# A change to a kernel

A Trainium2 kernel in Tile. Each change is traced through the code before it is run; then its result is given, and at the end why.

## The kernel

This version passes the check below. Lines that stand in the diff are not repeated here, as marked.

~~~python
import math
from contextlib import ExitStack
import concourse.bass as bass
import concourse.tile as tile
from concourse import mybir
from concourse.masks import make_identity
from concourse._compat import with_exitstack
F32 = mybir.dt.float32
AF = mybir.ActivationFunctionType
ALU = mybir.AluOpType
AX = mybir.AxisListType
P = 128
EPS = 1e-5
# ... lines 14 to 23 stand in the diff
    tc: tile.TileContext,
    x: bass.AP,
    norm_w: bass.AP,
    wa_t: bass.AP,
    wv_t: bass.AP,
    wo_t: bass.AP,
    rw_t: bass.AP,
    r_bias: bass.AP,
    gu_t: bass.AP,
    gu_bias: bass.AP,
    dn_t: bass.AP,
    dn_bias: bass.AP,
    c_in: bass.AP,
    w_mod: bass.AP,
    out: bass.AP,
):
    nc = tc.nc
# ... lines 41 to 87 stand in the diff
    nc.scalar.dma_start(rb_sb, r_bias.to_broadcast([P, E]))
    gub_sb = const.tile([P, E, 2 * IC], F32, name="gub_sb")
    nc.scalar.dma_start(gub_sb, gu_bias.rearrange("p (e j) -> p e j", e=E))
    dnb_sb = const.tile([E, D], F32, name="dnb_sb")
    nc.scalar.dma_start(dnb_sb, dn_bias)
    gu_sb = const.tile([P, E, 2 * I], F32, name="gu_sb")
    nc.scalar.dma_start(gu_sb, gu_t.rearrange("p (e j) -> p e j", e=E))
    dn_sb = const.tile([P, E * IC, D], F32, name="dn_sb")
# ... lines 96 to 428 stand in the diff
    from concourse.bass_utils import run_bass_kernel_spmd
    a = {n: np.asarray(v) for n, v in inputs.items()}
    E, I2, D = a["L0_ffn_gate_up_proj"].shape
# ... lines 432 to 438 stand in the diff
        "r_bias": a["L0_ffn_router_bias"].reshape(1, E),
        "gu_t": a["L0_ffn_gate_up_proj"].transpose(2, 0, 1).reshape(D, E * I2),
        "gu_bias": a["L0_ffn_gate_up_proj_bias"].reshape(E * I2 // 128, 128).T,
        "dn_t": a["L0_ffn_down_proj"].transpose(0, 2, 1),
        "dn_bias": a["L0_ffn_down_proj_bias"],
        "c": a["L0_c"],
        "w_mod": a["L0_wmod"],
    }
    nc = bacc.Bacc("TRN2", target_bir_lowering=False, num_devices=1)
    arrays, args = {}, []
    for name, v in laid.items():
        v = np.ascontiguousarray(v)
        arrays[f"in_{name}_dram"] = v
        args.append(
            nc.dram_tensor(f"in_{name}_dram", v.shape, mybir.dt.from_np(v.dtype), kind="ExternalInput").ap()
        )
    args.append(
        nc.dram_tensor("out_0_dram", laid["x"].shape, F32, kind="ExternalOutput").ap()
    )
    with tile.TileContext(nc) as tc:
        adaln_block_kernel(tc, *args)
    r = run_bass_kernel_spmd(nc, [arrays], core_ids=[0])
    return r.results[0]["out_0_dram"]
~~~

## The check

Each version is built for the chip and then run in the instruction-level simulator with its race detector on. The run must end, and the outputs must be finite and agree with the reference within bounds. A version can fail by a data race, a semaphore race, a deadlock, NaN or inf, wrong values, a read of memory that it has not written, or a refusal by the build. The simulator fills memory that was never written with NaN and refuses most reads of bytes that still belong to an earlier tile. Tile gives a tile its slot at its first write; tiles of one tag take their slots in the order in which the code first writes them, while other ready work may be reordered; a deadlock over slots is found when the kernel is built. The race detector takes semaphore waits and drains, with what follows from them, as order. Queue order serves between TensorE's matmuls and transposes, except in the row-tile case below; on another engine it does not order a compute instruction's write after an earlier compute instruction's read, whatever the distance. It also counts as data races, when nothing orders them, two engines on one PSUM bank and 32-partition quadrant, reads included; two matmuls from different row tiles of one tiling mode into one bank and quadrant; and two Pool instructions in which different Q7 cores both read or both write the same 16 partitions, the cores being counted from each operand's start partition. A wait on an engine's compute instruction covers its earlier compute instructions. Most reads of SBUF or PSUM bytes last written under another tensor's name are refused, padding included.

## Change 1, to the kernel above

~~~diff
--- before.py
+++ after.py
@@ -14,10 +14,7 @@
 ALPHA = 1.702
 LIMIT = 7.0
 TOP_K = 4
-SIG_MAX = 1.0 / (1.0 + math.exp(-ALPHA * LIMIT))
-def chain(*gens):
-    for g in gens:
-        yield from g
+SILU_MAX = ALPHA * LIMIT / (1.0 + math.exp(-ALPHA * LIMIT))
 @with_exitstack
 def adaln_block_kernel(
     ctx: ExitStack,
@@ -41,47 +38,54 @@
     B, T, D = x.shape
     H, M = 8, 16
     J = M + 1
-    NG = H * M
-    TT = P // B
-    NT = T // TT
-    KT = 4
-    NS = NT // KT
     E = rw_t.shape[1]
     I = dn_t.shape[1]
     IC = I // P
-    NW = KT * P
-    CHUNKS = [(0, 27), (27, 27), (54, 26), (80, 26), (106, 22)]
+    TQ = P // B
+    NCH = T // (2 * TQ)
+    CW = 2 * P
+    NP = NCH * TQ
+    NS = NCH // 2
+    NW = 2 * CW
+    GP = 2
+    GW = GP * B
+    NG = TQ // GP
     const = ctx.enter_context(tc.tile_pool(name="const", bufs=1))
-    sc_p = ctx.enter_context(tc.tile_pool(name="sc", bufs=2))
-    tile_p = ctx.enter_context(tc.tile_pool(name="tok", bufs=2))
-    scan_p = ctx.enter_context(tc.tile_pool(name="scan", bufs=3))
-    ffn_p = ctx.enter_context(tc.tile_pool(name="ffn", bufs=3))
+    xs_p = ctx.enter_context(tc.tile_pool(name="xs", bufs=9))
+    tok = ctx.enter_context(tc.tile_pool(name="tok", bufs=2))
+    lg_p = ctx.enter_context(tc.tile_pool(name="lg", bufs=3))
+    et_p = ctx.enter_context(tc.tile_pool(name="et", bufs=2))
+    scan_p = ctx.enter_context(tc.tile_pool(name="scan", bufs=2))
+    ffn_p = ctx.enter_context(tc.tile_pool(name="ffn", bufs=2))
     small = ctx.enter_context(tc.tile_pool(name="small", bufs=2))
+    dram = ctx.enter_context(tc.tile_pool(name="dram", bufs=2, space=bass.MemoryType.DRAM))
     PS = bass.MemoryType.PSUM
-    ps_gate = ctx.enter_context(tc.tile_pool(name="ps_gate", bufs=2, space=PS))
-    ps_gu = ctx.enter_context(tc.tile_pool(name="ps_gu", bufs=3, space=PS))
-    ps_dn = ctx.enter_context(tc.tile_pool(name="ps_dn", bufs=1, space=PS))
+    ps_s = ctx.enter_context(tc.tile_pool(name="ps_s", bufs=2, space=PS))
+    ps_mm = ctx.enter_context(tc.tile_pool(name="ps_mm", bufs=2, space=PS))
+    ps_gt = ctx.enter_context(tc.tile_pool(name="ps_gt", bufs=2, space=PS))
     ps_misc = ctx.enter_context(tc.tile_pool(name="ps_misc", bufs=2, space=PS))
     def misc_psum(name):
         return ps_misc.tile([P, 512], F32, tag="misc", name=name)
     c_sb = const.tile([B, D], F32, name="c_sb")
     nc.sync.dma_start(c_sb, c_in)
-    wmod_sb = const.tile([P, 6 * D], F32, name="wmod_sb")
+    wmod_sb = ffn_p.tile([P, 6 * D], F32, tag="wB", name="wmod_sb", bufs=1)
     nc.scalar.dma_start(wmod_sb, w_mod)
-    x_sb = const.tile([P, NT, D], F32, name="x_sb")
+    xs = {}
     def load_x(c):
-        nc.sync.dma_start(x_sb[:, c, :], x[:, c * TT : (c + 1) * TT, :])
-    for c in range(KT):
-        load_x(c)
-    wav = const.tile([P, NG * J + D], F32, name="wav")
-    nc.scalar.dma_start(wav[:, : NG * J], wa_t)
-    nc.scalar.dma_start(wav[:, NG * J :], wv_t)
+        xs[c] = xs_p.tile([P, 2, D], F32, tag="x", name=f"x{c}")
+        src = x.rearrange("b (c q k) d -> c k q b d", q=TQ, k=2)
+        for k in range(2):
+            nc.sync.dma_start(xs[c][:, k, :], src[c, k])
+    load_x(0)
+    load_x(1)
     nw_sb = const.tile([P, 1], F32, name="nw_sb")
     nc.sync.dma_start(nw_sb, norm_w)
+    wav = const.tile([P, (J + 1) * P], F32, name="wav")
+    nc.scalar.dma_start(wav[:, : J * P], wa_t)
+    nc.scalar.dma_start(wav[:, J * P :], wv_t)
+    load_x(2)
     wo_sb = const.tile([P, D], F32, name="wo_sb")
     nc.sync.dma_start(wo_sb, wo_t)
-    for c in range(KT, NT):
-        load_x(c)
     rw_sb = const.tile([P, E], F32, name="rw_sb")
     nc.scalar.dma_start(rw_sb, rw_t)
     rb_sb = const.tile([P, E], F32, name="rb_sb")
@@ -96,333 +100,467 @@
     nc.scalar.dma_start(dn_sb, dn_t.rearrange("e (ic p) d -> p (e ic) d", p=P))
     ident = const.tile([P, P], F32, name="ident")
     make_identity(nc, ident)
-    eps_sb = const.tile([P, 1], F32, name="eps_sb")
-    nc.gpsimd.memset(eps_sb, EPS)
-    state0 = const.tile([H * B, M], F32, name="state0")
+    same = const.tile([P, P], F32, name="same")
+    nc.gpsimd.memset(same, 1.0)
+    same3 = same.rearrange("p (h k) -> p h k", k=M)
+    nc.gpsimd.affine_select(
+        out=same3, in_=same3, compare_op=ALU.is_ge, fill=0.0, base=0,
+        pattern=[[-M, H], [0, M]], channel_multiplier=1,
+    )
+    nc.gpsimd.affine_select(
+        out=same3, in_=same3, compare_op=ALU.is_ge, fill=0.0, base=M - 1,
+        pattern=[[M, H], [0, M]], channel_multiplier=-1,
+    )
+    head = const.tile([H, P], F32, name="head")
+    nc.gpsimd.memset(head, 1.0)
+    head3 = head.rearrange("p (h k) -> p h k", k=M)
+    nc.gpsimd.affine_select(
+        out=head3, in_=head3, compare_op=ALU.is_equal, fill=0.0, base=0,
+        pattern=[[-1, H], [0, M]], channel_multiplier=1,
+    )
+    state0 = const.tile([P, B], F32, name="state0")
     nc.gpsimd.memset(state0, 0.0)
+    mhalf = const.tile([P, 2], F32, name="mhalf")
+    nc.gpsimd.memset(mhalf, -0.5)
     lower = const.tile([P, E, E], F32, name="lower")
     nc.gpsimd.memset(lower, 1.0)
     nc.gpsimd.affine_select(
         out=lower, in_=lower, compare_op=ALU.is_gt, fill=0.0, base=0,
         pattern=[[1, E], [-1, E]], channel_multiplier=0,
     )
+    mod = const.tile([P, 6, D], F32, name="mod")
+    def modulation():
+        sil = small.tile([B, D], F32, tag="sil", name="sil", bufs=1)
+        nc.scalar.activation(sil, c_sb, AF.Silu)
+        psil = misc_psum("psil")
+        nc.tensor.transpose(psil[:, :B], sil, ident[:B, :B])
+        silT = tok.tile([P, TQ, B], F32, tag="hn", name="silT")
+        nc.vector.tensor_copy(silT, psil[:, :B].unsqueeze(1).to_broadcast([P, TQ, B]))
+        for half in range(2):
+            pmod = misc_psum(f"pmod{half}")
+            nc.tensor.matmul(
+                pmod[:, : 3 * D],
+                silT.rearrange("p t b -> p (t b)"),
+                wmod_sb[:, half * 3 * D : (half + 1) * 3 * D],
+                start=True, stop=True,
+            )
+            m3 = mod[:, 3 * half : 3 * half + 3, :]
+            nc.scalar.copy(m3.rearrange("p a d -> p (a d)"), pmod[:, : 3 * D])
+            nc.vector.tensor_scalar(m3[:, 1, :], m3[:, 1, :], 1.0, None, ALU.add)
+            sgn = tok.tile([P, D], F32, tag="sgn", name=f"sgn{half}", bufs=1)
+            nc.vector.tensor_scalar(sgn, m3[:, 2, :], 0.0, 2.0, ALU.is_ge, ALU.mult)
+            mag = tok.tile([P, D], F32, tag="mag", name=f"mag{half}", bufs=1)
+            nc.vector.scalar_tensor_tensor(mag, m3[:, 2, :], -1.0, m3[:, 2, :], ALU.mult, ALU.max)
+            nc.vector.tensor_scalar(mag, mag, 0.25, None, ALU.max)
+            nc.vector.scalar_tensor_tensor(m3[:, 2, :], sgn, -1.0, mag, ALU.add, ALU.mult)
     ub1_sb = const.tile([P, E, IC], F32, name="ub1_sb")
-    nc.vector.tensor_scalar(ub1_sb, gub_sb[:, :, IC:], 1.0, None, ALU.add)
-    sig_c = const.tile([B, D], F32, name="sig_c")
-    nc.scalar.activation(sig_c, c_sb, AF.Sigmoid)
-    sil = const.tile([B, D], F32, name="sil")
-    nc.vector.tensor_tensor(sil, c_sb, sig_c, ALU.mult)
-    psil = misc_psum("psil")
-    nc.tensor.transpose(psil[:, :B], sil, ident[:B, :B])
-    silT = const.tile([P, B, TT], F32, name="silT")
-    nc.vector.tensor_copy(silT, psil[:, :B].unsqueeze(2).to_broadcast([P, B, TT]))
-    mod = const.tile([P, 6, D], F32, name="mod")
-    for half in range(2):
-        pmod = misc_psum(f"pmod{half}")
-        nc.tensor.matmul(
-            pmod[:, : 3 * D],
-            silT.rearrange("p b t -> p (b t)"),
-            wmod_sb[:, half * 3 * D : (half + 1) * 3 * D],
-            start=True, stop=True,
-        )
-        m3 = mod[:, 3 * half : 3 * half + 3, :]
-        nc.scalar.copy(m3.rearrange("p a d -> p (a d)"), pmod[:, : 3 * D])
-        nc.vector.tensor_scalar(m3[:, 1, :], m3[:, 1, :], 1.0, None, ALU.add)
-        sgn = const.tile([P, D], F32, name=f"sgn{half}")
-        nc.vector.tensor_scalar(sgn, m3[:, 2, :], 0.0, 2.0, ALU.is_ge, ALU.mult)
-        mag = const.tile([P, D], F32, name=f"mag{half}")
-        nc.vector.scalar_tensor_tensor(mag, m3[:, 2, :], -1.0, m3[:, 2, :], ALU.mult, ALU.max)
-        nc.vector.tensor_scalar(mag, mag, 0.25, None, ALU.max)
-        nc.vector.scalar_tensor_tensor(m3[:, 2, :], sgn, -1.0, mag, ALU.add, ALU.mult)
+    gb_sb = const.tile([P, E, IC], F32, name="gb_sb")
+    def biases():
+        nc.vector.tensor_scalar(ub1_sb, gub_sb[:, :, IC:], 1.0, None, ALU.add)
+        nc.vector.tensor_scalar(gb_sb, gub_sb[:, :, :IC], ALPHA, None, ALU.mult)
     def mod_row(i):
-        return mod[:, i, :].unsqueeze(1).to_broadcast([P, KT, D])
-    def layernorm(dst, src, scale_i, shift_i, tag):
-        mv = small.tile([P, KT, 2], F32, tag="mv" + tag, name="mv" + tag)
-        for k in range(KT):
+        return mod[:, i, :].unsqueeze(1).to_broadcast([P, 2, D])
+    todo = {}
+    def at(slot, fn, *args, o=5):
+        todo.setdefault((slot, o), []).append((fn, args))
+    def ln_stats(d, src, tag):
+        d["mv"] = small.tile([P, 2, 2], F32, tag="mv" + tag, name="mv" + tag)
+        for k in range(2):
             st = small.tile([P, 6], F32, tag="st" + tag, name="st" + tag)
             nc.vector.bn_stats(st, src[:, k, :])
-            nc.vector.bn_aggr(mv[:, k, :], st)
-        yield
-        rstd = small.tile([P, KT], F32, tag="rstd" + tag, name="rstd" + tag)
-        nc.scalar.activation(rstd, mv[:, :, 1], AF.Sqrt, bias=eps_sb)
-        yield
-        nc.vector.reciprocal(rstd, rstd)
-        for k in range(KT):
-            nc.vector.tensor_scalar(
-                dst[:, k, :], src[:, k, :], mv[:, k, 0:1], rstd[:, k : k + 1],
-                ALU.subtract, ALU.mult,
-            )
-        nc.vector.tensor_tensor(dst, dst, mod_row(scale_i), ALU.mult)
-        nc.vector.tensor_tensor(dst, dst, mod_row(shift_i), ALU.add)
-    h_tiles = {}
-    g_tiles = {}
-    y_tiles = {}
-    r_tiles = {}
-    f_tiles = {}
-    def ln1(s):
-        h = sc_p.tile([P, KT, D], F32, tag="h", name=f"h{s}", bufs=3)
-        yield from layernorm(h, x_sb[:, s * KT : (s + 1) * KT, :], 1, 0, "a")
-        yield
-        ms = small.tile([P, KT], F32, tag="ms", name=f"ms{s}")
-        for k in range(KT):
-            sq = tile_p.tile([P, D], F32, tag="sq", name=f"sq{s}_{k}")
-            nc.scalar.activation(sq, h[:, k, :], AF.Square, accum_out=ms[:, k : k + 1])
-        rr = small.tile([P, KT], F32, tag="rr", name=f"rr{s}", bufs=3)
-        nc.scalar.activation(rr, ms, AF.Sqrt, bias=eps_sb, scale=1.0 / D)
-        yield
-        nc.vector.reciprocal(rr, rr)
-        h_tiles[s] = (h, rr)
-        yield
-    def gates(c):
-        h, rr = h_tiles[c // KT]
-        k = c % KT
-        hn = tile_p.tile([P, D], F32, tag="hn", name=f"hn{c}")
-        nc.scalar.activation(hn, h[:, k, :], AF.Copy, scale=rr[:, k : k + 1])
+            nc.vector.bn_aggr(d["mv"][:, k, :], st)
+        rs = small.tile([P, 2], F32, tag="rs" + tag, name="rs" + tag)
+        nc.gpsimd.tensor_scalar(rs, d["mv"][:, :, 1], EPS, None, ALU.add)
+        nc.gpsimd.tensor_tensor(rs, rs, mhalf, ALU.pow)
+        d["rs"] = rs
+    def ln_apply(d, dst, src, tag):
+        nm = small.tile([P, 2], F32, tag="nm" + tag, name="nm" + tag)
+        nc.vector.scalar_tensor_tensor(
+            nm, d["mv"][:, :, 0], -1.0, d["rs"], ALU.mult, ALU.mult
+        )
+        for k in range(2):
+            nc.scalar.activation(
+                dst[:, k, :], src[:, k, :], AF.Identity,
+                bias=nm[:, k : k + 1], scale=d["rs"][:, k : k + 1],
+            )
+    def ln_mod(dst, scale_i, shift_i):
+        nc.gpsimd.tensor_tensor(dst, dst, mod_row(scale_i), ALU.mult)
+        nc.gpsimd.tensor_tensor(dst, dst, mod_row(shift_i), ALU.add)
+    G = {}
+    def g_ln(c):
+        G[c] = g = {}
+        ln_stats(g, xs[c], "a")
+    def g_h(c):
+        g = G[c]
+        g["h"] = tok.tile([P, 2, D], F32, tag="h", name=f"h{c}")
+        ln_apply(g, g["h"], xs[c], "a")
+    def g_mod(c):
+        ln_mod(G[c]["h"], 1, 0)
+    def g_sq(c):
+        g = G[c]
+        ms = small.tile([P, 2], F32, tag="ms", name=f"ms{c}")
+        for k in range(2):
+            sq = tok.tile([P, D], F32, tag="sq", name=f"sq{c}_{k}", bufs=1)
+            nc.scalar.activation(sq, g["h"][:, k, :], AF.Square, accum_out=ms[:, k : k + 1])
+        rr = small.tile([P, 2], F32, tag="rr", name=f"rr{c}")
+        nc.gpsimd.tensor_scalar(rr, ms, 1.0 / D, EPS, ALU.mult, ALU.add)
+        nc.gpsimd.tensor_tensor(rr, rr, mhalf, ALU.pow)
+        g["rr"] = rr
+    def g_hn(c):
+        g = G[c]
+        g["hn"] = tok.tile([P, 2, D], F32, tag="hn", name=f"hn{c}")
+        for k in range(2):
+            nc.scalar.activation(
+                g["hn"][:, k, :], g["h"][:, k, :], AF.Copy, scale=g["rr"][:, k : k + 1]
+            )
+    def g_tr(c):
+        g = G[c]
         ph = misc_psum(f"ph{c}")
-        nc.tensor.transpose(ph[:, :P], hn, ident)
-        hnT = tile_p.tile([P, P], F32, tag="hnT", name=f"hnT{c}")
-        nc.scalar.activation(hnT, ph[:, :P], AF.Copy, scale=nw_sb)
-        ee = tile_p.tile([P, NG, J], F32, tag="ee", name=f"ee{c}")
-        mx = tile_p.tile([P, NG], F32, tag="mx", name=f"mx{c}")
-        v = tile_p.tile([P, NG], F32, tag="v", name=f"v{c}")
-        yield
-        for g0, n in CHUNKS:
-            last = g0 + n == NG
-            w = n * J + (D if last else 0)
-            pg = ps_gate.tile([P, 512], F32, tag="pg", name=f"pg{c}_{g0}")
+        for k in range(2):
+            nc.tensor.transpose(ph[:, k * P : (k + 1) * P], g["hn"][:, k, :], ident)
+        g["hnT"] = tok.tile([P, CW], F32, tag="hnT", name=f"hnT{c}")
+        nc.scalar.activation(g["hnT"], ph[:, :CW], AF.Copy, scale=nw_sb)
+    def g_xg(c):
+        g = G[c]
+        nc.gpsimd.tensor_tensor(g["h"], g["h"], mod_row(2), ALU.mult)
+        nc.gpsimd.tensor_tensor(xs[c], xs[c], g["h"], ALU.add)
+    def g_mm(c, b):
+        g = G[c]
+        if b == 0:
+            g["L"] = lg_p.tile([P, J + 1, CW], F32, tag="L", name=f"L{c}")
+        pg = ps_mm.tile([P, 2, CW], F32, tag="mm", name=f"pg{c}_{b}")
+        for jj in range(2):
+            j = 2 * b + jj
             nc.tensor.matmul(
-                pg[:, :w], hnT, wav[:, g0 * J : g0 * J + w], start=True, stop=True
-            )
-            pg3 = pg[:, : n * J].rearrange("p (g j) -> p g j", j=J)
-            nc.scalar.copy(ee[:, g0 : g0 + n, :], pg3)
-            if last:
-                nc.scalar.copy(v, pg[:, n * J : w])
-            yield
-        nc.vector.tensor_reduce(mx, ee, AX.X, ALU.max)
-        yield
+                pg[:, jj, :], wav[:, j * P : (j + 1) * P], g["hnT"], start=True, stop=True
+            )
+        nc.scalar.copy(g["L"][:, 2 * b : 2 * b + 2, :], pg)
+    def half(p, i=None, n=1):
+        w = P // n
+        return slice(p * P + (i or 0) * w, p * P + ((i or 0) + 1) * w if i is not None else (p + 1) * P)
+    def g_max(c, p, i):
+        g = G[c]
+        if p == 0 and i == 0:
+            g["mx"] = tok.tile([P, CW], F32, tag="mx", name=f"mx{c}")
+        cols = half(p, i, 2)
+        nc.vector.tensor_reduce(
+            g["mx"][:, cols], g["L"][:, :J, cols].rearrange("p j t -> p t j"), AX.X, ALU.max
+        )
+    JP = [(0, 9), (9, J)]
+    def g_sub(c, p, i):
+        g = G[c]
+        j0, j1 = JP[i]
+        e = g["L"][:, j0:j1, half(p)]
         nc.gpsimd.tensor_tensor(
-            ee, ee, mx.unsqueeze(2).to_broadcast([P, NG, J]), ALU.subtract
-        )
-        yield
-        nc.scalar.activation(ee, ee, AF.Exp)
-        yield
-        z = tile_p.tile([P, NG], F32, tag="z", name=f"z{c}")
-        nc.vector.tensor_reduce(z, ee, AX.X, ALU.add)
+            e, e, g["mx"][:, half(p)].unsqueeze(1).to_broadcast([P, j1 - j0, P]), ALU.subtract
+        )
+    def g_exp(c, p):
+        e = G[c]["L"][:, :J, half(p)]
+        nc.scalar.activation(e, e, AF.Exp)
+    def g_sum(c, p, i):
+        g = G[c]
+        if p == 0 and i == 0:
+            g["z"] = tok.tile([P, CW], F32, tag="z", name=f"z{c}")
+        cols = half(p, i, 2)
+        nc.vector.tensor_reduce(
+            g["z"][:, cols], g["L"][:, :J, cols].rearrange("p j t -> p t j"), AX.X, ALU.add
+        )
+    def g_rec(c, p):
+        z = G[c]["z"][:, half(p)]
         nc.vector.reciprocal(z, z)
-        yield
-        g = scan_p.tile([H * B, TT, M, J], F32, tag="g", name=f"g{c}")
+    def g_norm(c, p, i):
+        g = G[c]
+        j0, j1 = JP[i]
+        e = g["L"][:, j0:j1, half(p)]
         nc.gpsimd.tensor_tensor(
-            ee, ee, z.unsqueeze(2).to_broadcast([P, NG, J]), ALU.mult
-        )
-        nc.gpsimd.tensor_tensor(ee[:, :, 0], ee[:, :, 0], v, ALU.mult)
-        for hh in range(H):
-            nc.sync.dma_start(
-                g[hh * B : (hh + 1) * B].rearrange("b t i j -> b t (i j)"),
-                ee[:, hh * M : (hh + 1) * M, :].rearrange("p i j -> p (i j)"),
-            )
-        g_tiles[c] = g
-        yield
-    def scan(c):
-        g = g_tiles.pop(c)
-        ys = scan_p.tile([H * B, TT, M], F32, tag="ys", name=f"ys{c}")
-        prev = state0 if c == 0 else y_tiles[c - 1][:, TT - 1, :]
-        for t in range(TT):
-            a = g[:, t, :, 1:]
-            nc.vector.tensor_tensor(
-                a, a, prev.unsqueeze(1).to_broadcast([H * B, M, M]), ALU.mult
-            )
-            nc.vector.tensor_reduce(ys[:, t, :], g[:, t, :, :], AX.X, ALU.add)
-            prev = ys[:, t, :]
-            yield
-        y_tiles[c] = ys
-    def attn_out(c):
-        s, k = c // KT, c % KT
-        ys = y_tiles[c]
-        yt = tile_p.tile([P, D], F32, tag="yt", name=f"yt{c}")
-        for hh in range(H):
-            nc.sync.dma_start(yt[:, hh * M : (hh + 1) * M], ys[hh * B : (hh + 1) * B])
-        yield
-        yield
-        py = misc_psum(f"py{c}")
-        nc.tensor.transpose(py[:, :P], yt, ident)
-        ytT = tile_p.tile([P, P], F32, tag="ytT", name=f"ytT{c}")
-        nc.scalar.copy(ytT, py[:, :P])
-        po = misc_psum(f"po{c}")
-        nc.tensor.matmul(po[:, :D], ytT, wo_sb, start=True, stop=True)
-        if k == 0:
-            r_tiles[s] = sc_p.tile([P, KT, D], F32, tag="r", name=f"r{s}")
-        yield
-        nc.vector.tensor_tensor(r_tiles[s][:, k, :], po[:, :D], h_tiles[s][0][:, k, :], ALU.add)
-        yield
-    def attn_post(s):
-        r = r_tiles.pop(s)
-        x1 = sc_p.tile([P, KT, D], F32, tag="x1", name=f"x1_{s}")
-        nc.vector.tensor_tensor(r, r, mod_row(2), ALU.mult)
-        nc.vector.tensor_tensor(x1, r, x_sb[:, s * KT : (s + 1) * KT, :], ALU.add)
-        h2 = sc_p.tile([P, KT, D], F32, tag="h2", name=f"h2_{s}")
-        yield from layernorm(h2, x1, 4, 3, "b")
-        ph = misc_psum(f"ph2_{s}")
-        for k in range(KT):
-            nc.tensor.transpose(ph[:, k * P : (k + 1) * P], h2[:, k, :], ident)
-        h2T = sc_p.tile([P, NW], F32, tag="h2T", name=f"h2T_{s}")
-        nc.scalar.copy(h2T, ph)
-        yield
+            e, e, g["z"][:, half(p)].unsqueeze(1).to_broadcast([P, j1 - j0, P]), ALU.mult
+        )
+        if i == 0:
+            u = g["L"][:, 0, half(p)]
+            nc.gpsimd.tensor_tensor(u, u, g["L"][:, J, half(p)], ALU.mult)
+    def g_et(c, i0, n):
+        g = G[c]
+        if i0 == 0:
+            g["U"] = et_p.tile([H, M, P], F32, tag="U", name=f"U{c}")
+            nc.sync.dma_start(g["U"], g["L"][:, 0, half(0)])
+            g["ET"] = et_p.tile([P, M, P], F32, tag="ET", name=f"ET{c}")
+        for i in range(i0, i0 + n):
+            nc.sync.dma_start(g["ET"][:, i, :], g["L"][i :: M, 1:J, half(0)])
+    S = {}
+    SV = {}
+    state = {"s": state0}
+    PR = {}
+    def s_u(gr):
+        c, r = divmod(gr, NG)
+        S[gr] = ps_s.tile([P, (M + 1) * GW], F32, tag="S", name=f"S{gr}")
+        nc.tensor.matmul(
+            S[gr][:, : M * GW].rearrange("p (i w) -> p i w", w=GW),
+            head, G[c]["U"][:, :, r * GW : (r + 1) * GW], start=True, stop=False,
+            skip_group_check=True,
+        )
+    def s_even(n):
+        c, q = divmod(n, TQ)
+        pr = scan_p.tile([P, M, B], F32, tag="pr", name=f"pr{n}", bufs=3)
+        nc.vector.tensor_tensor(
+            pr, G[c]["ET"][:, :, q * B : (q + 1) * B],
+            state["s"].unsqueeze(1).to_broadcast([P, M, B]), ALU.mult,
+        )
+        sl = n % GP
+        nc.tensor.matmul(
+            S[n // GP][:, : M * GW].rearrange("p (i w) -> p i w", w=GW)[:, :, sl * B : (sl + 1) * B],
+            same, pr, start=False, stop=True, skip_group_check=True,
+        )
+    def s_odd(n):
+        c, q = divmod(n, TQ)
+        sl = n % GP
+        bank = S[n // GP]
+        sm = bank[:, : M * GW].rearrange("p (i w) -> p i w", w=GW)[:, :, sl * B : (sl + 1) * B]
+        ed = G[c]["L"][:, :J, P + q * B : P + (q + 1) * B]
+        nc.vector.tensor_tensor(ed[:, 1:, :], ed[:, 1:, :], sm, ALU.mult)
+        s2 = bank[:, M * GW + sl * B : M * GW + (sl + 1) * B]
+        nc.vector.tensor_reduce(s2, ed.rearrange("p j b -> p b j"), AX.X, ALU.add)
+        state["s"] = s2
+    HG = NG // 2
+    def s_out(gr):
+        hc, r = divmod(gr, HG)
+        if r == 0:
+            SV[hc] = scan_p.tile([P, HG, (M + 1) * GW], F32, tag="SV", name=f"SV{hc}")
+        nc.scalar.copy(SV[hc][:, r, :], S.pop(gr))
+    A = {}
+    def a_y(c, hf):
+        if hf == 0:
+            A[c] = {
+                "yP": scan_p.tile([P, NG, GW], F32, tag="yP", name=f"yP{c}"),
+                "yD": scan_p.tile([P, NG, GW], F32, tag="yD", name=f"yD{c}"),
+            }
+        sv = SV.pop(2 * c + hf)
+        src = sv[::M, :, : M * GW].rearrange("h r (i w) -> h i r w", w=GW)
+        nc.sync.dma_start(A[c]["yP"][:, hf * HG : (hf + 1) * HG, :], src)
+        nc.gpsimd.tensor_copy(A[c]["yD"][:, hf * HG : (hf + 1) * HG, :], sv[:, :, M * GW :])
+    def a_mm(c):
+        a = A[c]
+        a["po"] = misc_psum(f"po{c}")
+        for k, y in enumerate((a["yP"], a["yD"])):
+            nc.tensor.matmul(
+                a["po"][:, k * P : (k + 1) * P], y.rearrange("p r w -> p (r w)"), wo_sb,
+                start=True, stop=True,
+            )
+    def a_x1(c):
+        a = A[c]
+        t = tok.tile([P, 2, D], F32, tag="t", name=f"t{c}", bufs=1)
+        nc.vector.tensor_tensor(
+            t, a["po"][:, :CW].rearrange("p (k d) -> p k d", d=D), mod_row(2), ALU.mult
+        )
+        nc.gpsimd.tensor_tensor(xs[c], xs[c], t, ALU.add)
+    def a_ln(c):
+        ln_stats(A[c], xs[c], "b")
+    def a_h(c):
+        A[c]["h"] = tok.tile([P, 2, D], F32, tag="h2", name=f"h2_{c}", bufs=1)
+        ln_apply(A[c], A[c]["h"], xs[c], "b")
+    def a_mod(c):
+        ln_mod(A[c]["h"], 4, 3)
+    F = {}
+    def a_tr(c):
+        s, r = divmod(c, 2)
+        ph = misc_psum(f"ph2_{c}")
+        for k in range(2):
+            nc.tensor.transpose(ph[:, k * P : (k + 1) * P], A[c]["h"][:, k, :], ident)
+        if r == 0:
+            F[s] = {"h2T": ffn_p.tile([P, NW], F32, tag="h2T", name=f"h2T{s}")}
+        nc.scalar.copy(F[s]["h2T"][:, r * CW : (r + 1) * CW], ph[:, :CW])
+    KT = NW // P
+    def r_lg(s):
+        f = F[s]
         pr = misc_psum(f"pr{s}")
         for k in range(KT):
             nc.tensor.matmul(
-                pr[:, k * E : (k + 1) * E], h2T[:, k * P : (k + 1) * P], rw_sb,
+                pr[:, k * E : (k + 1) * E], f["h2T"][:, k * P : (k + 1) * P], rw_sb,
                 start=True, stop=True,
             )
-        lg = small.tile([P, KT, E], F32, tag="lg", name=f"lg{s}")
+        f["lg"] = lg = small.tile([P, KT, E], F32, tag="lg", name=f"lg{s}")
         nc.vector.tensor_tensor(
             lg, pr[:, : KT * E].rearrange("p (k e) -> p k e", e=E),
             rb_sb.unsqueeze(1).to_broadcast([P, KT, E]), ALU.add,
         )
         lmx = small.tile([P, KT], F32, tag="lmx", name=f"lmx{s}")
         nc.vector.tensor_reduce(lmx, lg, AX.X, ALU.max)
-        le = small.tile([P, KT, E], F32, tag="le", name=f"le{s}")
+        f["le"] = le = small.tile([P, KT, E], F32, tag="le", name=f"le{s}")
         nc.vector.tensor_tensor(
             le, lg, lmx.unsqueeze(2).to_broadcast([P, KT, E]), ALU.subtract
         )
+    def r_exp(s):
+        le = F[s]["le"]
         nc.scalar.activation(le, le, AF.Exp)
-        yield
-        other = lg.unsqueeze(2).to_broadcast([P, KT, E, E])
-        mine = lg.unsqueeze(3).to_broadcast([P, KT, E, E])
-        gt = small.tile([P, KT, E, E], F32, tag="gt", name=f"gt{s}")
+    def r_rank(s):
+        f = F[s]
+        other = f["lg"].unsqueeze(2).to_broadcast([P, KT, E, E])
+        mine = f["lg"].unsqueeze(3).to_broadcast([P, KT, E, E])
+        gt = small.tile([P, KT, E, E], F32, tag="gt", name=f"gt{s}", bufs=1)
         nc.vector.tensor_tensor(gt, other, mine, ALU.is_gt)
-        eq = small.tile([P, KT, E, E], F32, tag="eq", name=f"eq{s}")
+        eq = small.tile([P, KT, E, E], F32, tag="eq", name=f"eq{s}", bufs=1)
         nc.vector.tensor_tensor(eq, other, mine, ALU.is_equal)
         eqf = eq.rearrange("p k e f -> p k (e f)")
-        nc.vector.tensor_tensor(
+        nc.gpsimd.tensor_tensor(
             eqf, eqf,
             lower.rearrange("p e f -> p (e f)").unsqueeze(1).to_broadcast([P, KT, E * E]),
             ALU.mult,
         )
-        nc.vector.tensor_tensor(gt, gt, eq, ALU.add)
+        nc.gpsimd.tensor_tensor(gt, gt, eq, ALU.add)
+        f["gt"] = gt
+    def r_comb(s):
+        f = F[s]
         rank = small.tile([P, KT, E], F32, tag="rank", name=f"rank{s}")
-        nc.vector.tensor_reduce(rank, gt, AX.X, ALU.add)
-        yield
+        nc.vector.tensor_reduce(rank, f["gt"], AX.X, ALU.add)
         comb = small.tile([P, KT, E], F32, tag="comb", name=f"comb{s}")
-        nc.vector.scalar_tensor_tensor(comb, rank, float(TOP_K), le, ALU.is_lt, ALU.mult)
+        nc.vector.scalar_tensor_tensor(comb, rank, float(TOP_K), f["le"], ALU.is_lt, ALU.mult)
         cs = small.tile([P, KT], F32, tag="cs", name=f"cs{s}")
         nc.vector.tensor_reduce(cs, comb, AX.X, ALU.add)
         nc.vector.reciprocal(cs, cs)
         nc.vector.tensor_tensor(
             comb, comb, cs.unsqueeze(2).to_broadcast([P, KT, E]), ALU.mult
         )
-        yield
+        f["comb"] = comb
+    def r_bc(s):
+        f = F[s]
         pc = misc_psum(f"pc{s}")
         for k in range(KT):
-            nc.tensor.transpose(pc[:E, k * P : (k + 1) * P], comb[:, k, :], ident)
-        cT = small.tile([E, NW], F32, tag="cT", name=f"cT{s}")
-        nc.scalar.copy(cT, pc[:E, :])
-        pb = misc_psum(f"pb{s}")
-        for k in range(KT):
+            nc.tensor.transpose(pc[:E, k * P : (k + 1) * P], f["comb"][:, k, :], ident)
+        f["cT"] = small.tile([E, NW], F32, tag="cT", name=f"cT{s}")
+        nc.scalar.copy(f["cT"], pc[:E, :])
+        cA = ffn_p.tile([P, NW], F32, tag="w", name=f"cA{s}")
+        nc.scalar.mul(cA[:E, :], pc[:E, :], 1.0 / ALPHA)
+        f["cD"] = dram.tile([E, NW], F32, tag="cD", name=f"cD{s}")
+        nc.sync.dma_start(f["cD"], cA[:E, :])
+    def r_wb(s, e0, n):
+        f = F[s]
+        if e0 == 0:
+            f["wB"] = ffn_p.tile([P, E, NW], F32, tag="wB", name=f"wB{s}", bufs=1)
+        src = f["cD"][e0 : e0 + n].rearrange("e n -> (e n)").unsqueeze(0)
+        nc.sync.dma_start(f["wB"][:, e0 : e0 + n, :], src.to_broadcast([P, n * NW]))
+    def e_front(s, u):
+        e, ic = divmod(u, IC)
+        f = F[s]
+        pup = ps_mm.tile([P, NW], F32, tag="mm", name=f"pup{s}_{u}")
+        nc.tensor.matmul(
+            pup, gu_sb[:, e, I + ic * P : I + (ic + 1) * P], f["h2T"], start=True, stop=True
+        )
+        up = ffn_p.tile([P, NW], F32, tag="up", name=f"up{s}_{u}", bufs=5)
+        nc.scalar.activation(up, pup, AF.Identity, bias=ub1_sb[:, e, ic : ic + 1])
+        nc.gpsimd.tensor_scalar(up, up, 1.0 + LIMIT, 1.0 - LIMIT, ALU.min, ALU.max)
+        f["up", u] = up
+    def e_gate(s, u):
+        e, ic = divmod(u, IC)
+        f = F[s]
+        pgt = ps_gt.tile([P, NW], F32, tag="gt", name=f"pgt{s}_{u}")
+        nc.tensor.matmul(
+            pgt, gu_sb[:, e, ic * P : (ic + 1) * P], f["h2T"], start=True, stop=True
+        )
+        nc.scalar.activation(pgt, pgt, AF.Silu, bias=gb_sb[:, e, ic : ic + 1], scale=ALPHA)
+        f["gt", u] = pgt
+    def e_act(s, u):
+        f = F[s]
+        up = f["up", u]
+        nc.vector.scalar_tensor_tensor(up, f.pop(("gt", u)), SILU_MAX, up, ALU.min, ALU.mult)
+    def e_down(s, e):
+        f = F[s]
+        pd = misc_psum(f"pd{s}_{e}")
+        for ic in range(IC):
             nc.tensor.matmul(
-                pb[:, k * D : (k + 1) * D], cT[:, k * P : (k + 1) * P], dnb_sb,
-                start=True, stop=True,
-            )
-        y = sc_p.tile([P, KT, D], F32, tag="y", name=f"y{s}")
-        nc.scalar.copy(y.rearrange("p k d -> p (k d)"), pb)
-        f_tiles[s] = (x1, h2T, comb, y)
-        yield
-    def experts(s, es):
-        x1, h2T, comb, y = f_tiles[s]
-        acts = {}
-        def front(e, ic):
-            pgt = ps_gu.tile([P, NW], F32, tag="gu", name=f"pgt{s}_{e}_{ic}")
-            nc.tensor.matmul(pgt, gu_sb[:, e, ic * P : (ic + 1) * P], h2T, start=True, stop=True)
-            pup = ps_gu.tile([P, NW], F32, tag="gu", name=f"pup{s}_{e}_{ic}")
-            nc.tensor.matmul(
-                pup, gu_sb[:, e, I + ic * P : I + (ic + 1) * P], h2T, start=True, stop=True
-            )
-            gt = ffn_p.tile([P, NW], F32, tag="gate", name=f"gate{s}_{e}_{ic}")
-            nc.scalar.activation(gt, pgt, AF.Identity, bias=gub_sb[:, e, ic : ic + 1])
-            up = ffn_p.tile([P, NW], F32, tag="up", name=f"up{s}_{e}_{ic}")
-            nc.scalar.activation(up, pup, AF.Identity, bias=ub1_sb[:, e, ic : ic + 1])
-            sg = ffn_p.tile([P, NW], F32, tag="sg", name=f"sg{s}_{e}_{ic}")
-            nc.scalar.activation(sg, gt, AF.Sigmoid, scale=ALPHA)
-            return gt, up, sg
-        def back(e, ic, gt, up, sg):
-            if ic == 0:
-                acts[e] = ffn_p.tile([P, IC, NW], F32, tag="act", name=f"act{s}_{e}", bufs=2)
-            nc.vector.tensor_scalar(up, up, 1.0 - LIMIT, 1.0 + LIMIT, ALU.max, ALU.min)
-            nc.vector.scalar_tensor_tensor(up, gt, LIMIT, up, ALU.min, ALU.mult)
-            nc.vector.scalar_tensor_tensor(acts[e][:, ic, :], sg, SIG_MAX, up, ALU.min, ALU.mult)
-        def down(e):
-            act = acts.pop(e)
-            pd = ps_dn.tile([P, KT, D], F32, tag="pd", name=f"pd{s}_{e}")
-            for k in range(KT):
-                for ic in range(IC):
-                    nc.tensor.matmul(
-                        pd[:, k, :], act[:, ic, k * P : (k + 1) * P], dn_sb[:, e * IC + ic, :],
-                        start=(ic == 0), stop=(ic == IC - 1),
-                    )
-            return pd
-        def combine(e, pd):
-            for k in range(KT):
-                nc.vector.scalar_tensor_tensor(
-                    y[:, k, :], pd[:, k, :], comb[:, k, e : e + 1], y[:, k, :], ALU.mult, ALU.add
-                )
-        waiting, downs = None, None
-        for e in es:
-            for ic in range(IC):
-                made = (e, ic, *front(e, ic))
-                yield
-                if downs is not None:
-                    combine(*downs)
-                    downs = None
-                if waiting is not None:
-                    back(*waiting)
-                    if waiting[1] == IC - 1:
-                        downs = (waiting[0], down(waiting[0]))
-                waiting = made
-                yield
-        back(*waiting)
-        if downs is not None:
-            combine(*downs)
-        downs = (waiting[0], down(waiting[0]))
-        yield
-        combine(*downs)
-        yield
-    def finish(s):
-        x1, _, _, y = f_tiles.pop(s)
-        nc.vector.tensor_tensor(y, y, mod_row(5), ALU.mult)
-        nc.vector.tensor_tensor(y, y, x1, ALU.add)
-        for k in range(KT):
-            c = s * KT + k
-            nc.sync.dma_start(out[:, c * TT : (c + 1) * TT, :], y[:, k, :])
-        yield
-    def run(gen):
-        for _ in gen:
-            pass
-    run(ln1(0))
-    run(gates(0))
-    run(gates(1))
-    for c in range(NT):
-        s, k = c // KT, c % KT
-        beside = []
-        if c > 0:
-            beside.append(attn_out(c - 1))
-        if k == 1 and s + 1 < NS:
-            beside.append(ln1(s + 1))
-        if c + 2 < NT:
-            beside.append(gates(c + 2))
-        if s > 0:
-            if k == 0:
-                beside.append(attn_post(s - 1))
-            beside.append(experts(s - 1, range(k * E // KT, (k + 1) * E // KT)))
-            if k == KT - 1:
-                beside.append(finish(s - 1))
-        other = chain(*beside)
-        for _ in scan(c):
-            next(other, None)
-            next(other, None)
-        run(other)
-    run(attn_out(NT - 1))
-    run(attn_post(NS - 1))
-    run(experts(NS - 1, range(E)))
-    run(finish(NS - 1))
+                pd, dn_sb[:, e * IC + ic, :], f.pop(("up", e * IC + ic)),
+                start=(ic == 0), stop=(ic == IC - 1),
+            )
+        f["pd", e] = pd
+    def e_comb(s, e):
+        f = F[s]
+        pd = f.pop(("pd", e))
+        if e == 0:
+            f["yT"] = ffn_p.tile([P, NW], F32, tag="yT", name=f"yT{s}")
+            nc.vector.tensor_tensor(f["yT"], pd, f["wB"][:, e, :], ALU.mult)
+            return
+        w = ffn_p.tile([P, NW], F32, tag="w", name=f"w{s}_{e}")
+        nc.vector.tensor_tensor(w, pd, f["wB"][:, e, :], ALU.mult)
+        nc.gpsimd.tensor_tensor(f["yT"], f["yT"], w, ALU.add)
+    def e_out(s, r):
+        f = F[s]
+        c = 2 * s + r
+        pb = misc_psum(f"pb{c}")
+        for k in range(2):
+            blk = slice((2 * r + k) * P, (2 * r + k + 1) * P)
+            o = pb[:, k * P : (k + 1) * P]
+            nc.tensor.matmul(o, f["yT"][:, blk], ident, start=True, stop=False)
+            nc.tensor.matmul(o, f["cT"][:, blk], dnb_sb, start=False, stop=True)
+        t = tok.tile([P, 2, D], F32, tag="y", name=f"y{c}", bufs=1)
+        nc.vector.tensor_tensor(
+            t, pb[:, :CW].rearrange("p (k d) -> p k d", d=D), mod_row(5), ALU.mult
+        )
+        nc.gpsimd.tensor_tensor(t, t, xs[c], ALU.add)
+        dst = out.rearrange("b (c q k) d -> c k q b d", q=TQ, k=2)
+        for k in range(2):
+            nc.sync.dma_start(dst[c, k], t[:, k, :])
+    for n in range(-1, NP):
+        if n >= 0:
+            at(n, s_odd, n, o=0)
+        if n + 1 < NP:
+            at(n, s_even, n + 1, o=1)
+    for gr in range(NP // GP):
+        at(gr * GP - 2, s_u, gr, o=0 if gr == 0 else 2)
+        at(gr * GP + GP, s_out, gr, o=2)
+    at(-60, modulation)
+    at(-30, biases)
+    for c in range(NCH):
+        s0 = c * TQ
+        if c >= 3:
+            at(s0 - 48, load_x, c)
+        at(s0 - 44, g_ln, c)
+        at(s0 - 43, g_h, c)
+        at(s0 - 42, g_mod, c)
+        at(s0 - 41, g_sq, c)
+        at(s0 - 40, g_hn, c)
+        at(s0 - 39, g_tr, c)
+        at(s0 - 38, g_xg, c)
+        for b in range((J + 1) // 2):
+            at(s0 - 37 + b * 16 // 9, g_mm, c, b)
+        for p in range(2):
+            for i in range(2):
+                at(s0 - 20 + 2 * p + i, g_max, c, p, i)
+                at(s0 - 19 + 2 * p + i, g_sub, c, p, i)
+                at(s0 - 14 + 3 * p + i, g_sum, c, p, i)
+                at(s0 - 11 + 3 * p + i, g_norm, c, p, i)
+            at(s0 - 15, g_exp, c, p)
+            at(s0 - 12 + 3 * p, g_rec, c, p)
+        for r in range(4):
+            at(s0 - 9 + r, g_et, c, 4 * r, 4)
+        e0 = s0 + TQ
+        at(s0 + TQ // 2 + 1, a_y, c, 0, o=3)
+        at(e0 + 1, a_y, c, 1, o=3)
+        at(e0 + 3, a_mm, c)
+        at(e0 + 3, a_x1, c)
+        at(e0 + 4, a_ln, c)
+        at(e0 + 5, a_h, c)
+        at(e0 + 5, a_mod, c)
+        at(e0 + 6, a_tr, c)
+    for s in range(NS):
+        e0 = (2 * s + 2) * TQ
+        at(e0 + 7, r_lg, s)
+        at(e0 + 8, r_exp, s)
+        at(e0 + 8, r_rank, s)
+        at(e0 + 9, r_comb, s)
+        at(e0 + 10, r_bc, s)
+        for k in range(4):
+            at(e0 + 11 + k, r_wb, s, 2 * k, 2)
+        for u in range(E * IC):
+            at(e0 + 7 + 2 * u, e_front, s, u)
+            at(e0 + 8 + 2 * u, e_gate, s, u)
+            at(e0 + 9 + 2 * u, e_act, s, u)
+        for e in range(E):
+            at(e0 + 12 + 4 * e, e_down, s, e)
+            at(e0 + 14 + 4 * e, e_comb, s, e)
+        at(e0 + 44, e_out, s, 0)
+        at(e0 + 45, e_out, s, 1)
+    with tc.manual_schedule():
+        for key in sorted(todo):
+            for fn, args in todo[key]:
+                fn(*args)
 def kernel(**inputs):
     import numpy as np
     import concourse.bacc as bacc
@@ -432,7 +570,7 @@
     laid = {
         "x": a["L0_attn_x"],
         "norm_w": a["L0_attn_norm_w"].reshape(D, 1),
-        "wa_t": a["L0_attn_W_a"].T,
+        "wa_t": a["L0_attn_W_a"].reshape(D, 17, D).transpose(2, 1, 0).reshape(D, 17 * D),
         "wv_t": a["L0_attn_W_v"].T,
         "wo_t": a["L0_attn_W_out"].T,
         "rw_t": a["L0_ffn_router_weight"].T,
~~~

### Trace

1. The diff, in order.
 - Constants: `SIG_MAX` becomes `SILU_MAX`, and `chain` goes.
 - Setup: new `TQ`, `NCH`, `CW`, `GP`, `NG` and new pools: `xs` 9, `tok` 2, `lg` 3, `et` 2, `scan` 2, `ffn` 2 and a DRAM pool. PSUM pools are `ps_s`, `ps_mm`, `ps_gt`, `ps_misc`, two buffers each.
 - Loads: `x` in chunks of [P, 2, D], `wmod_sb` on tag `wB`, new masks `same`, `head`, and the constant tile `mhalf`.
 - Modulation, biases and LayerNorm become functions placed by `at(slot, fn, ..., o)`.
 - Gates: tags `h`, `hn`, `hnT`, `L`, `mx`, `z`, `U`, `ET`.
 - Scan: tags `S`, `pr`, `SV`. Output: `yP`, `yD`, `t`, `h2`. Router and experts: `cT`, `cD`, `wB`, `up`, `gt`, `yT`.
 - The end sorts `todo` and emits it under `tc.manual_schedule()`. The host relays `wa_t`.

2. Sizes. The input program is not printed in full, so B is inferred. The S tile holds 17·2B floats. The expert plan spends 2 slots on each of E·IC units per two chunks, and `r_wb` covers 8 experts. `e_comb` of expert 7 runs at e0+42 and the next `wB` is written at e0+43 if two chunks span 32 slots. This fits B=8, TQ=16, GW=16, NG=8, HG=4, E=8, IC=2. S then takes 1088 bytes, one bank. Eight PSUM tiles of one bank each fill exactly 8 banks. NCH is even and at least 4, since `load_x(2)` is unconditional and NS pairs chunks.

3. SBUF space in bytes per partition. Const is about 40,100, x 9,216, L 3·18,432 = 55,296, and U with ET 32,768. Scan is 12,288, ffn 38,912, tok 14,848 and small about 8,450. The sum is about 211,900 against about 208 KiB. It is close but fits.

4. Weight layout. `reshape(D, 17, D).transpose(2, 1, 0)` puts column j·128+g for output g·17+j. `g_mm` takes `wav[:, j*P:(j+1)*P]` for j=0..16 and the v block at 17, giving [g, tokens]. Nine trips write L rows 0..17. This is consistent.

5. PSUM accumulation in the scan. `s_u` uses `start=True` over columns 0..255 of the bank. `s_even` then adds with `start=False` to columns whose bits are set by `s_u`. The Trainium skill's page on PSUM says `first_mm` clears bits over the whole bank and that a later matmul without it adds where the bit is set. VectorE writes of column 256 on do not alter bits, and no other group opens there. Holds.

6. S lifetime. `s_out(g)` is at slot 2g+2, o=2. `s_u(g+2)` is at 2(g+2)-2 = 2g+2, o=2. In the list `s_out(g)` was appended at iteration g and `s_u(g+2)` at iteration g+2, so the read of the old bank comes first. The carried `state["s"]` is read by `s_even(2g+2)` at slot 2g+1. Two buffers suffice in this order, but each new S from the third on needs an earlier ScalarE copy.

7. Operands. `s_odd` has one PSUM tensor input and one SBUF input, and `e_act` has one PSUM input. ScalarE writes `pgt` in fp32. The Pool operations use SBUF only. `s_u` reads `head` and U on 8 partitions. None breaks the memory rules.

8. x lifetime. Chunk c is last read by `e_out` at 16c+76 (even) or 16c+61 (odd). Chunk c+9 is loaded at 16c+96. Free in time. `wB`: `wmod_sb` is read at -60, and the first `r_wb` comes at 43. Fine.

9. Are the maxima complete before they are subtracted? For chunk 0, p=0: `g_max(0,0,0)` is at -20 and writes `mx` columns 0..63. `g_sub(0,0,0)` is at -19, and `g_max(0,0,1)`, which writes columns 64..127, is also at -19. The loop over i appends the `g_sub` of i=0 before the `g_max` of i=1, both with o=5. `g_sub` reads `g["mx"][:, half(p)]`, columns 0..127. Columns 64..127 of the first `mx` have no writer by then. This is a fault: unwritten bytes are read, and the later maximum reads a partly shifted L.

10. Sums: `g_sum` for p=0 is at -14 and -13, `g_rec` at -12, `g_norm` at -11 and -10. For p=1 it is -11 and -10, then -9, then -8 and -7. These are complete in order.

11. L lifetime. `lg_p` has 3 buffers. The first write of L(c) is the copy in `g_mm(c, 0)` at 16c-37. The last read is `s_odd`, with `ed = G[c]["L"][:, :J, P + q*B : ...]`, q=15, at slot 16c+15. L(3) is first written at 48-37 = 11. At slot 11, L(0) still has `s_odd(12)` to `s_odd(15)` ahead, L(1) is complete but its scan starts at slot 16, and L(2) is being used too. Three are live and a fourth is wanted.

12. Could the copy simply wait while the other engines go on? It is `nc.scalar.copy(g["L"][:, 0:2, :], pg)` on ScalarE at slot 11, and it needs L(0) released after `s_odd(15)`. `s_odd(14)` and `s_odd(15)` need `S[7]`, which `s_u(7)` opens at slot 12. With two banks, `s_u(7)` needs `s_out(5)`, a ScalarE copy at slot 2·5+2 = 12, after the blocked copy. The Trainium skill states that the ScalarE queue is strict FIFO. So the copy waits for `s_odd(15)`, that waits for `s_u(7)`, that waits for `s_out(5)`, and that sits behind the copy. The cycle closes, with the emitted order fixed by `manual_schedule`. A middle chunk c repeats it at 16c+11, and only the last three chunks have no successor.

13. Remaining lifetimes. `h2T` is first written at 32s+22 and last read at 32s+70, and its second successor comes at 32s+86. U and ET are written from 16c-9 and read up to about 16c+14, and the second successor comes at 16c+23. `hnT`, `z` and `SV` also fit.

14. Weighing. Two faults stand: the early read of `mx` in step 9 and the slot cycle on `L` in step 12. The slot cycle is found while the kernel is built, before any data is simulated, so it should be met first. The unwritten `mx` columns would come next, as an unwritten read or NaN. The forecast is a deadlock over the slots of tag `L`; the main doubt is whether the `mx` read is caught earlier.

Verdict before the run: it deadlocks (chance of passing: 4 in 100).

### Result

The version deadlocked.

~~~text
DeadlockException: Deadlock detected!
Tile L3_605 (needed by I-609, InstTensorCopy from kernel.py::237) is waiting for a slot of tag 'L' of pool 'lg' (bufs=3); all of that tag's slots are held by L0_210, L1_284, L2_399.
Tile S7_616 (needed by I-617, InstMatmult from kernel.py::296) is waiting for a slot of tag 'S' of pool 'ps_s' (bufs=2); all of that tag's slots are held by S5_551, S6_592.
If the tiles on a line above must be live at the same time, raise bufs= for their tag or give some of them another tag.
  line 596, in kernel: with tile.TileContext(nc) as tc:
~~~

## Trying a fix

Steps 11 and 12 found it: `L3_605` wants a fourth `L` slot at slot 11, and `S7_616`, refused beside `S5_551` and `S6_592`, follows from the blocked copy. Later `g_mm` calls supply the slot; SBUF has no room for `bufs=4`. Step 9's early `g_sub` is mended too.

~~~diff
--- before.py
+++ after.py
@@ -520,9 +520,9 @@
         at(s0 - 38, g_xg, c)
         for b in range((J + 1) // 2):
-            at(s0 - 37 + b * 16 // 9, g_mm, c, b)
+            at(s0 - 32 + b * 4 // 3, g_mm, c, b)
         for p in range(2):
             for i in range(2):
                 at(s0 - 20 + 2 * p + i, g_max, c, p, i)
-                at(s0 - 19 + 2 * p + i, g_sub, c, p, i)
+                at(s0 - 18 + 2 * p + i, g_sub, c, p, i)
                 at(s0 - 14 + 3 * p + i, g_sum, c, p, i)
                 at(s0 - 11 + 3 * p + i, g_norm, c, p, i)
~~~

L(c+3) is now first written at 16c+16, after the last `s_odd` on L(c) at 16c+15. The ninth `g_mm` falls at s0-22, before `g_max` at s0-20, and `hnT` still fits two slots. Each `g_sub` follows both maxima of its half, and the last stands before its `g_exp` at s0-15. No space is added. The remaining risk is a fault in the never simulated scan, `pow` or `Silu` parts, or in the tight SBUF total. Chance of passing: 80 in 100.

The patched version was refused by the build.

~~~text
ValueError: Unable to balance aps with more than 3 dims for APs yP0_563 and SV0_444 with shapes [128, 4, 1, 16] and [8, 16, 4, 16]; aps [[128, 128], [16, 4], [1, 1], [1, 16]] and [[17408, 8], [16, 16], [272, 4], [1, 16]]
  Generated at kernel.py:338
  line 596, in kernel: with tile.TileContext(nc) as tc:
~~~

### A second try, on top of the first

The slot deadlock no longer shows, and a build refusal that it hid does; the first cause stands. The message names `yP0_563`, shape [128, 4, 1, 16], and `SV0_444`, shape [8, 16, 4, 16]. That is the `dma_start` in `a_y`, which moves four `r` rows at once. The source walks 8 heads, 16 `i` at step 16, 4 `r` at step 272 and 16 words. Its `r` and words cannot merge, and `i` lies outside `r`. So the source needs four dims, over the limit of 3. The change's `h i r w` rearrangement set this off. A repair must drop one dim. Fixing `r` leaves [8, 16, 16] against [128, 16], the form that `g_et` already uses. The other printed DMAs need three dims or fewer.

~~~diff
--- before.py
+++ after.py
@@ -335,6 +335,7 @@
             }
         sv = SV.pop(2 * c + hf)
-        src = sv[::M, :, : M * GW].rearrange("h r (i w) -> h i r w", w=GW)
-        nc.sync.dma_start(A[c]["yP"][:, hf * HG : (hf + 1) * HG, :], src)
+        for r in range(HG):
+            src = sv[::M, r, : M * GW].rearrange("h (i w) -> h i w", w=GW)
+            nc.sync.dma_start(A[c]["yP"][:, hf * HG + r, :], src)
         nc.gpsimd.tensor_copy(A[c]["yD"][:, hf * HG : (hf + 1) * HG, :], sv[:, :, M * GW :])
     def a_mm(c):
~~~

Each transfer now has three dims and sends the words of head h, output i to partition 16h+i, as before. Four transfers per half write disjoint columns of `yP`, so the eight of a chunk fill the tile before `a_mm`. Tiles, slots and space are unchanged. What stays open is numerical or simulator trouble in the scan banks, `pow` or `Silu`, none of which has been simulated yet. Chance of passing: 80 in 100.

The patched version passed the check.

The run confirms the three edits together, in the check only; the patched version was not run on a chip, and no run tested the `g_sub` edit alone. The patch cures both build faults and keeps the change. It gives up five slots of lead for the first `g_mm`, and one `yP` transfer per half becomes four. `s0 - 33` would also place the first `g_mm` after `s_odd` at 16c+15, through `o`.

## Why change 1 failed

The deciding rule, that a tile gets its slot at its first write and the tiles of one tag in code order, comes from the stated rules of Tile. No printed rule says that `tc.manual_schedule()` keeps the emitted order on each engine; the message fits it. ScalarE's strict FIFO is in the Trainium skill's PSUM page. Before the change the tile `ee`, into which ScalarE copied the gate products, did not have to last through a scan: it was sent by DMA into the separate tile `g`, which the scan read, and the order was left to the scheduler.

The second fault has its own rule, given by the build's refusal: each side of a DMA must need at most 3 dims once it is matched to the other. An outer dim that cannot merge counts, even where the other side alone is simple.

On a chip. The build stops while the instructions are being ordered, so no program exists and nothing reaches a chip.

The trace in hindsight. The forecast of a deadlock was right, by the true cause. One number is off: step 3, "Const is about 40,100"; with the inferred sizes the tiles add to 40,556, so the total is near 212,330, still under about 212,800. Step 2's B=8 and TQ=16 were inferred; the messages' tile numbers and shapes agree with them.

Step 14 counts two faults, but a third stood in `a_y`: its DMA was refused once the deadlock was gone, and no step had counted its dims. Step 14 also expected the `mx` columns to come next; a refusal by the build comes before any simulated read, so the DMA came first. Step 9's early read of `mx` was never simulated, because the build of change 1 stopped before it. The patched version does not have it: `g_sub` moves to `s0 - 18 + 2 * p + i`, after both `g_max` calls of that half.

To carry over. In a hand-placed schedule under `tc.manual_schedule()`, compare the slot of each first write in a tag with the last accesses, reads or writes, of the tag's earlier tiles, and see whether `bufs` of them are still live. If they are, check whether the late accesses depend, directly or through other tiles, on anything that stands behind that write in its engine's queue. For a DMA that regroups partitions, also count the dims left on each side once the two are matched.
